# A change to a kernel

A Trainium2 kernel in raw Bass for eight cores. Each change is traced through the code before it is run; then its result is given, and at the end why.

## The inputs

From the reference program:

~~~python
kernel_name = 'mk_adj_preln_d2_adj_r2_8a7747'
~~~

The reference program's inputs, by name, type and shape, before any split over the cores:

~~~text
x: float32 [1354, 128]
adj: float32 [1354, 1354]
L0_gnn_weight: float32 [128, 128]
L0_gnn_bias: float32 [128]
L1_gnn_Wq: float32 [1024, 128]
L1_gnn_Wk: float32 [1024, 128]
L1_gnn_Wv: float32 [1024, 128]
L1_gnn_Wo: float32 [128, 1024]
~~~

## The kernel

This version passes the check below. Parts that the changes do not touch are left out, as marked.

~~~python
import struct
import concourse.bass as bass
from concourse import mybir
from contextlib import ExitStack
F32 = mybir.dt.float32
F16 = mybir.dt.float16
ALU = mybir.AluOpType
ACT = mybir.ActivationFunctionType
AX_X = mybir.AxisListType.X
N, D, H = 1354, 128, 8
P = 128
CORES = 8
C = D * H
HEADS = D // CORES
EXTRA = 96
TILES = -(-N // P)
FULL = N // TILES
ROWS = FULL + 1
LASTROW = FULL * TILES
PADN = TILES * P
ROWPAD = TILES * ROWS
LEADROWS = 11
OUTROWS = 170
MINE = 182
HALF = MINE // 2
BLOCKS = [(0, HALF), (HALF, MINE - 1 - HALF)]
STREAM = (MINE - 1) * D
OBLOCKS = OUTROWS + 1
FIRST_ROWS = 36
STORES = [(0, 0, FIRST_ROWS), (0, FIRST_ROWS, BLOCKS[0][1] - FIRST_ROWS), (1, 0, BLOCKS[1][1])]
Z = 4
ZW = D // Z
LN_EPS = 1e-5
LOWEST = -3e38
MIN_NORM = 1e-15
MAX_NORM = 1.0 - 0.004
ARTANH_CLIP = 1.0 - 2.0 ** -23
ARTANH_MAX_NORM = 3.1063029
SCALE = float(D) ** -0.5
BANK = 512
PAIRS = 422
POOLW_QUIET = 520
EDGES = (0, BANK, N - BANK, N)
ADDED = 120
LOWEST_ADDED = -60000.0
ADDED_AT = EDGES[2] - ADDED
EXP_COLS = [(a, b - a) for a, b in zip(EDGES, EDGES[1:])]
SUMW = 339
SUM_COLS = [(c * SUMW, min(SUMW, N - c * SUMW)) for c in range(4)]
SLOTS = 3
LAST_BLOCK, EDGE = divmod(D + (HEADS - 1) * N, D)
LAST_COLS = [(max(0, g * SLOTS * D - EDGE), min(N, (g + 1) * SLOTS * D - EDGE)) for g in range(4)]
LEAST_SUM = 1e-37
TWO_ONES = struct.unpack("<f", struct.pack("<2e", 1.0, 1.0))[0]
EXTRA_TILES = [(0, 5), (5, 10), (10, TILES)]
VROW = H + 1
LEAD = 4
EXPS_AFTER = ((6,), (2, 5, 6))
MAXIMA_AFTER = ((4,), (1, 3, 4))
EARLY_MAXIMA = 3
EXTRA_TURN = 3
V_TURN = 9
GROUPS = (0, P // 2)
SPLIT_ROWS = 4 * H
SCORE_ROWS = P // 2
MAX_ROWS = SCORE_ROWS - 1
WARM = (4, 2, 9, 8, 2, 0, 1)
LAG = 5
QUARTER = BANK // D
ROW_BANKS = [(b, QUARTER * b, min(QUARTER, TILES - QUARTER * b)) for b in range(-(-TILES // QUARTER))]
LAST_LAG = 2
QUIET = (HEADS - 1) * TILES - LEAD
OUT_ROWS = [HALF, LAST_BLOCK - HALF]
def stream_at(h):
    return LEADROWS * D + (h - 1) * N
def queries(h):
    return (0, N) if h else (N - EXTRA, EXTRA)
def order_of_maxima():
    order = [(h, s) for h in range(1, HEADS + 1) for s in range(TILES)]
    return order[:EXTRA_TURN] + [(0, 0)] + order[EXTRA_TURN:]
def max_tiles(h):
    return TILES if h else 1
def weighed_before(h):
    return len(EXTRA_TILES) + (h - 1) * TILES if h else 0
def parts_before(h):
    return len(EXTRA_TILES) + (h - 1) * 2 * TILES if h else 0
def lag_at(g):
    return max(LAST_LAG, LAG - max(0, g - QUIET + 1))
def sums_beside(h, i):
    g = (h - 1) * TILES + i
    return [(1 + n // TILES, n % TILES) for n in range(max(0, g - lag_at(g - 1)), g - lag_at(g) + 1)]
def sums_before(h):
    return 1 + (h - 1) * TILES if h else 0
def build_block(nc, x, x_mine, adj_t, adj_mine, w0_t, bias, carry, wqk, wv, wo, earlier, out):
    ctx = ExitStack()
    with ctx:
        def sb(name, shape, dt=F32):
            return ctx.enter_context(nc.sbuf_tensor(name, shape, dt))
        def ps(name, shape):
            return ctx.enter_context(nc.psum_tensor(name, shape, F32))
        def sem(name):
            return ctx.enter_context(nc.semaphore(name))
        q_split = nc.dram_tensor("q_split", (2 * H, STREAM), F16, kind="Internal").ap()
        k_split = nc.dram_tensor("k_split", (2 * H, STREAM), F16, kind="Internal").ap()
        pair_split = nc.dram_tensor("pair_split", (2 * H, STREAM // 2), F16, kind="Internal").ap()
        v_rows = nc.dram_tensor("v_rows", (STREAM, VROW), F32, kind="Internal").ap()
        o_cols = nc.dram_tensor("o_cols", (VROW, OBLOCKS * D), F32, kind="Internal").ap()
        adj_sb = sb("adj_sb", [P, TILES * N])
        adj = adj_sb[:].rearrange("p (t n) -> p t n", t=TILES)
        ring = sb("ring", [P, TILES * N])
        probs = [ring[:, t * N:(t + 1) * N] for t in range(TILES)]
        probs_extra = probs[TILES - 1][:, 0:TILES * EXTRA].rearrange("p (t u) -> p t u", u=EXTRA)
        ring_at = [0]
        def in_ring(words):
            ring_at[0] += words
            return ring[:, ring_at[0] - words:ring_at[0]]
# ... lines 117 to 150 left out
        adj_max = sb("adj_max", [P, TILES])
        key_weight = sb("key_weight", [P, TILES])
        top_max = sb("top_max", [P, 1])
        neg_top = sb("neg_top", [P, 1])
# ... lines 155 to 164 left out
        wpair_sb = sb("wpair_sb", [P, H, D // 2])
        diff = [sb(f"diff{b}", [P, PAIRS]) for b in range(2)]
        q_ops = [sb(f"q_ops{b}", [P, PADN], F16) for b in range(3)]
        k_ops = [sb(f"k_ops{b}", [P, PADN], F16) for b in range(3)]
        pair_ops = [sb(f"pair_ops{b}", [P, PAIRS], F16) for b in range(3)]
        v_sb = [sb(f"v_sb{b}", [P, TILES * VROW]) for b in range(2)]
        part_max = [sb(f"part_max{b}", [P, TILES, 2]) for b in range(2)]
        neg_max = [sb(f"neg_max{b}", [P, TILES], F16) for b in range(2)]
        o_sb = sb("o_sb", [P, SUMW])
        o_edge = sb("o_edge", [VROW, EDGE])
        o_last = sb("o_last", [P, SLOTS * D])
        last_sum = sb("last_sum", [P, 4, SLOTS])
        last_normed = sb("last_normed", [P, H, 4 * SLOTS])
        o_rows = [sb(f"o_rows{i}", [P, VROW, D]) for i in range(2)]
        recip_sum = sb("recip_sum", [P, 2, D])
        o_t = sb("o_t", [P, H, MINE])
        y_rows = mine_sup
        s_ps = ps("s_ps", [P, 4, BANK])
        t_ps = ps("t_ps", [P, 3, BANK])
        o_ps = ps("o_ps", [P, BANK])
        turn_ps = s_ps[:, 0:2, :].rearrange("p b (h r) -> p (b h) r", r=D)
        y_ps = [s_ps[:, 2, 0:D], t_ps[:, 1, 0:D]]
# ... lines 187 to 195 left out
        ident_set, pads_set, ones_set, o_pads_set = sem("ident_set"), sem("pads_set"), sem("ones_set"), sem("o_pads_set")
# ... lines 197 to 203 left out
        top_max_ready, neg_top_ready, v_weighted, key_weight_ready, ident_half_set, adj_scored, adj_high, adj_split, wpair_ready, table_loaded = sem("top_max_ready"), sem("neg_top_ready"), sem("v_weighted"), sem("key_weight_ready"), sem("ident_half_set"), sem("adj_scored"), sem("adj_high"), sem("adj_split"), sem("wpair_ready"), sem("table_loaded")
        e_ready = sem("e_ready")
        proj_done, high_done, low_done = sem("proj_done"), sem("high_done"), sem("low_done")
        qk_stored = [[sem(f"qk_stored{i}_{w}") for w in range(3)] for i in range(len(STORES))]
        v_stored = [sem(f"v_stored{i}") for i in range(len(STORES))]
        ops_loaded = [sem(f"ops_loaded{b}") for b in range(3)]
        v_loaded = [sem(f"v_loaded{b}") for b in range(2)]
        neg_max_placed = [sem(f"neg_max_placed{b}") for b in range(2)]
        diff_ready, relu_ready = sem("diff_ready"), sem("relu_ready")
        singles_ready, singles_maxed = sem("singles_ready"), sem("singles_maxed")
# ... lines 214 to 216 left out
        vec_probs, side_probs, pool_probs = sem("vec_probs"), sem("side_probs"), sem("pool_probs")
        tile_summed, sums_copied = sem("tile_summed"), sem("sums_copied")
        sums_stored = [sem(f"sums_stored{b}") for b in range(2)]
        o_early, o_loaded, recip_ready, normed = sem("o_early"), sem("o_loaded"), sem("recip_ready"), sem("normed")
        edge_placed, edge_added, last_turned, last_placed = sem("edge_placed"), sem("edge_added"), sem("last_turned"), sem("last_placed")
        o_turned, o_t_low, o_t_high, y_ready, y_added, out_stored = sem("o_turned"), sem("o_t_low"), sem("o_t_high"), sem("y_ready"), sem("y_added"), sem("out_stored")
        block = ctx.enter_context(nc.Block())
        PADS = 3 * 5 + 4
        def ops_of(h):
            return 8 * 16 * (h // 3 + 1)
        def placed_of(h):
            return 32 * (h // 2 + 1)
        def stored_of(h):
            return 64 * (h // 2 + 1) - (48 if h % 2 == 0 else 0)
        def after_tile(h, i):
            ahead, s = h + 1 + (i + LEAD) // TILES, (i + LEAD) % TILES
            return (ahead, s) if ahead <= HEADS else None
        def max_ps(m):
            first = m <= TILES
            return max_banks[m % 2 if first else 0], 2 if first or m == TILES + 1 else 1
        def pool_queries(h, i):
            return ADDED_AT if after_tile(h, i) else POOLW_QUIET
        def tile_before(h, i):
            g = (h - 1) * TILES + i - 1
            return (1 + g // TILES, g % TILES) if g >= 0 else None
        def tile_behind(h, i):
            g = (h - 1) * TILES + i + 1
            return (1 + g // TILES, g % TILES) if g < HEADS * TILES else None
        def pairs_beside(h, i):
            before = tile_before(h, i)
            return after_tile(*before) if before else None
        def sided_before(h, i):
            return max(0, (h - 1) * TILES + i - QUIET)
        MAXIMA = order_of_maxima()
        TURN = {tile: m for m, tile in enumerate(MAXIMA)}
        FIRST_MAXIMA = MAXIMA[:1 + TILES + LEAD]
        @block.sync
        def _(sp):
            sp.dma_start(x_rows[:], x.rearrange("(p t) d -> p t d", t=TILES)).then_inc(x_loaded, 16)
            sp.dma_start(w0_sb[:, 0:D], w0_t).then_inc(w0_loaded, 16)
            sp.dma_start(bias_b[:], bias.to_broadcast([P, D])).then_inc(bias_loaded, 16)
            sp.dma_start(adj_mine_sb, adj_mine.rearrange("(p t) r -> p t r", t=TILES)).then_inc(adj_mine_loaded, 16)
            sp.dma_start(mine_x[0:HALF, :, :], x_mine.rearrange("(s p) d -> p s d", s=2)).then_inc(mine_loaded, 16)
            sp.dma_start(carry_sb[:], carry.to_broadcast([P, 2 * Z])).then_inc(mine_loaded, 16)
            sp.dma_start(wqk_sb, wqk.rearrange("p (w h j) -> p w h j", w=2, h=H)).then_inc(w_loaded, 16)
            sp.dma_start(wv_sb, wv).then_inc(w_loaded, 16)
# ... lines 263 to 266 left out
            def load_operands(h):
                b, first = h % 3, stream_at(h)
                u0, n = queries(h)
                q_src = q_split[:, first + u0:first + u0 + n].unsqueeze(1).to_broadcast([2 * H, 2, n])
                if h == 1:
                    sp.wait_ge(qk_stored[0][0], 16)
                for g in GROUPS:
                    sp.dma_start(q_ops[b][g:g + SPLIT_ROWS, 0:n], q_src).then_inc(ops_loaded[b], 16)
                if h == 1:
                    sp.wait_ge(qk_stored[0][1], 16)
                for g in GROUPS:
                    for r in (g, g + 2 * H):
                        sp.dma_start(k_ops[b][r:r + 2 * H, 0:N], k_split[:, first:first + N]).then_inc(ops_loaded[b], 16)
                if h == 1:
                    sp.wait_ge(qk_stored[0][2], 16)
                for r in (0, 2 * H):
                    sp.dma_start(pair_ops[b][r:r + 2 * H, :], pair_split[:, first // 2:first // 2 + PAIRS]).then_inc(ops_loaded[b], 16)
            def load_v(h):
                b, first = h % 2, stream_at(h)
                src = v_rows[first:first + LASTROW, :].rearrange("(p t) c -> p (t c)", t=TILES)
                sp.dma_start(v_sb[b][0:FULL, :], src).then_inc(v_loaded[b], 16)
                sp.dma_start(v_sb[b][FULL:ROWS, 0:VROW], v_rows[first + LASTROW:first + N, :]).then_inc(v_loaded[b], 16)
            def place_neg_max(h):
                b, q = h % 2, q_ops[h % 3]
                for g in GROUPS:
                    row = slice(g + MAX_ROWS, g + SCORE_ROWS)
                    if h:
                        sp.dma_start(q[row, 0:ROWS * TILES], neg_max[b][0:ROWS, :]).then_inc(neg_max_placed[b], 16)
                    else:
                        sp.dma_start(q[row, 0:EXTRA], neg_max[b][0:EXTRA, 0:1]).then_inc(neg_max_placed[b], 16)
            def store_sums(h):
                b = h % 2
                if h:
                    for c, (c0, w) in enumerate(SUM_COLS):
                        at = D + (h - 1) * N + c0
                        sp.dma_start(o_cols[:, at:at + w], o_sb[32 * c:32 * c + VROW, 0:w]).then_inc(sums_stored[b], 16)
                else:
                    sp.dma_start(o_cols[:, D - EXTRA:D], o_sb[0:VROW, 0:EXTRA]).then_inc(sums_stored[b], 16)
            v_by_row = v_rows.rearrange("(r j) c -> r (j c)", j=D)
            def store_qk(i):
                k, p0, n = STORES[i]
                r0 = BLOCKS[k][0] + p0
                for w, (arr, width) in enumerate(((q_split, D), (k_split, D), (pair_split, D // 2))):
                    sp.wait_ge(low_done, 5 * k + min(2 * w + 2, 5))
                    sp.dma_start(arr[:, r0 * width:(r0 + n) * width].rearrange("r (p j) -> p r j", j=width),
                                 stage[k][w][p0:p0 + n, :, :]).then_inc(qk_stored[i][w], 16)
            def store_v(i):
                k, p0, n = STORES[i]
                r0 = BLOCKS[k][0] + p0
                sp.wait_ge(high_done, 7 * (k + 1))
                sp.dma_start(v_by_row[r0:r0 + n, :], v_stage[k][p0:p0 + n, :]).then_inc(v_stored[i], 16)
# ... lines 318 to 334 left out
                sp.wait_ge(v_stored[i], 16)
            for h in range(1, HEADS + 1):
                sp.wait_ge(shifted_ready, parts_before(h))
                if h + 2 <= HEADS:
                    load_operands(h + 2)
                if h + 1 <= HEADS:
                    sp.wait_ge(tile_summed, sums_before(h))
                    load_v(h + 1)
                sp.wait_ge(sums_copied, h)
                store_sums(h - 1)
                if h + 1 <= HEADS:
                    sp.wait_ge(neg_max_ready, h + 2)
                    place_neg_max(h + 1)
                blocks = o_cols.rearrange("c (b j) -> b c j", j=D)
                if h == HEADS - 1:
                    sp.wait_ge(o_pads_set, 1)
                    for early in (HEADS - 4, HEADS - 3):
                        sp.wait_ge(sums_stored[early % 2], stored_of(early))
                    sp.dma_start(o_rows[0][0:1, :, D - EXTRA:D], blocks[0:1, :, D - EXTRA:D]).then_inc(o_early, 16)
                    sp.dma_start(o_rows[0][1:HALF, :, :], blocks[1:HALF, :, :]).then_inc(o_early, 16)
                elif h == HEADS:
                    c0, w = SUM_COLS[3]
                    sp.dma_start(o_edge[:], o_sb[96:96 + VROW, w - EDGE:w]).then_inc(edge_placed, 16)
                    for early in (HEADS - 2, HEADS - 1):
                        sp.wait_ge(sums_stored[early % 2], stored_of(early))
                    sp.dma_start(o_rows[1][0:OUT_ROWS[1], :, :], blocks[HALF:LAST_BLOCK, :, :]).then_inc(o_loaded, 16)
            sp.wait_ge(y_added, 1)
            sp.dma_start(out[0:HALF - LEADROWS, :], y_rows[LEADROWS:HALF, 0, :]).then_inc(out_stored, 16)
            sp.wait_ge(y_added, 2)
            sp.dma_start(out[HALF - LEADROWS:OUTROWS, :], y_rows[0:OUTROWS + LEADROWS - HALF, 1, :]).then_inc(out_stored, 16)
            sp.wait_ge(out_stored, 32)
        @block.gpsimd
        def _(pool):
            nc.gpsimd.memset(ident[:], 0.0).then_inc(ident_set, 1)
            pool.wait_ge(ident_set, 1)
            nc.gpsimd.affine_select(out=ident[:], in_=ident[:], compare_op=ALU.not_equal, fill=1.0,
                                    base=0, pattern=[[-1, P]], channel_multiplier=1).then_inc(ident_set, 1)
            pool.wait_ge(ident_set, 2)
            nc.gpsimd.memset(o_rows[0][:], 1.0).then_inc(o_pads_set, 1)
            nc.gpsimd.memset(stat[:], 1.0).then_inc(stat_set, 1)
            for k in range(2):
                nc.gpsimd.memset(v_stage[k][:].rearrange("p (j k) -> p j k", k=VROW)[:, :, H], 1.0).then_inc(ones_set, 1)
            pool.wait_ge(ones_set, 2)
            nc.gpsimd.memset(ones_row[:], 1.0).then_inc(ones_set, 1)
            pool.wait_ge(ones_set, 3)
            pads = [buf[:, N:PADN] for buf in k_ops] + [buf[:].bitcast(F32) for buf in q_ops + pair_ops] + [buf[:] for buf in v_sb + part_max]
            for part in pads:
                nc.gpsimd.memset(part, 0.0).then_inc(pads_set, 1)
            pool.wait_ge(xt_ready, len(ROW_BANKS))
            pool.wait_ge(w_loaded, 32)
            nc.gpsimd.tensor_tensor(wpair_sb[:], wqk_sb[:, 1, :, 1::2], wqk_sb[:, 1, :, 0::2], ALU.subtract).then_inc(wpair_ready, 1)
            pool.wait_ge(wpair_ready, 1)
            for i, g in enumerate(GROUPS):
                pool.wait_ge(pads_set, len(pads) + 3 * i)
                for buf in k_ops:
                    nc.gpsimd.memset(buf[g + SPLIT_ROWS:g + 2 * SPLIT_ROWS, 0:N].bitcast(F32), TWO_ONES).then_inc(pads_set, 1)
            pool.wait_ge(pads_set, PADS)
            nc.gpsimd.tensor_scalar(ident_half[:], ident[:], 1.0, None, ALU.mult).then_inc(ident_half_set, 1)
            tt, ts = nc.gpsimd.tensor_tensor, nc.gpsimd.tensor_scalar
            A = slice(0, ROWS)
            def split_adj(t):
                pool.wait_ge(adj_loaded[t // 4], 16)
                score, high, low = adj_score[t % 2][A, :], adj_halves[A, t, 0:ADDED], adj_halves[A, t, ADDED:2 * ADDED]
                ts(score, adj[A, t, ADDED_AT:EDGES[2]], adj_max[A, t:t + 1], 2.0 / SCALE, ALU.subtract, ALU.mult).then_inc(adj_scored, 1)
                pool.wait_ge(adj_scored, 2 * t + 1)
                ts(score, score, LOWEST_ADDED, None, ALU.max).then_inc(adj_scored, 1)
                pool.wait_ge(adj_scored, 2 * t + 2)
                ts(high, score, 1.0, None, ALU.mult).then_inc(adj_high, 1)
                pool.wait_ge(adj_high, t + 1)
                tt(low, score, high, ALU.subtract).then_inc(adj_split, 1)
            for t in range(TILES):
                pool.wait_ge(adj_max_ready, t + 1)
                ts(adj_shift[A, t:t + 1], adj_max[A, t:t + 1], -2.0, None, ALU.mult).then_inc(adj_shift_ready, 1)
                if t >= EARLY_MAXIMA:
                    split_adj(t - EARLY_MAXIMA)
            for t in range(TILES - EARLY_MAXIMA, TILES):
                split_adj(t)
            nc.gpsimd.memset(o_t[:], 0.0).then_inc(o_pads_set, 1)
            pool.wait_ge(adj_split, TILES)
            pool.wait_ge(e_ready, TILES)
            def weigh_v(h):
                pool.wait_ge(v_loaded[h % 2], 32 * (h // 2 + 1))
                rows = v_sb[h % 2][A, 0:TILES * VROW].rearrange("p (t c) -> p t c", c=VROW)
                tt(rows, rows, key_weight[A, :].unsqueeze(2).to_broadcast([ROWS, TILES, VROW]), ALU.mult).then_inc(v_weighted, 1)
            pool.wait_ge(key_weight_ready, 1)
            for h in range(2):
                weigh_v(h)
            for h in range(1, HEADS + 1):
                for t in range(TILES):
                    if t == V_TURN and h < HEADS:
                        weigh_v(h + 1)
                    pool.wait_ge(exp_done, parts_before(h) + 2 * t + 1)
                    cols = slice(0, pool_queries(h, t))
                    tt(probs[t][A, cols], probs[t][A, cols], adj[A, t, cols], ALU.mult).then_inc(pool_probs, 1)
        A = slice(0, ROWS)
        M = slice(0, HALF)
        def st(name, n=TILES):
            return stat[A, at_stat[name], 0:n]
        def own(name):
            return own_stat[M, at_own[name], :]
        B = TILES + 1
        def bank_of(k, c):
            return proj_bank[c if k == 0 else c % 4]
        def high_rows(c):
            r, n = 4 * (c % 2), 4 if c < 4 else H
            return slice(r, r + n) if c < 2 else slice(2 * r, 2 * (r + n), 2)
        def low_rows(c):
            r, n = 4 * (c % 2), 4 if c < 4 else H
            return slice(H + r, H + r + n) if c < 2 else slice(2 * r + 1, 2 * (r + n), 2)
# ... lines 444 to 446 left out
        def _(act):
            asked = [0]
            def answer(dst, src, func):
                asked[0] += 1
                act.wait_ge(stat_ready, asked[0])
                nc.scalar.activation(dst, src, func).then_inc(stat_done, 1)
            def load_table(func):
                act.wait_ge(ones_set, 3)
                nc.scalar.activation(table_scratch[:], ones_row[0:1, 0:1], func).then_inc(table_loaded, 1)
            def exp_adj(t):
                act.wait_ge(adj_shift_ready, t + 1)
                for cols in (slice(0, ADDED_AT), slice(EDGES[2], N)):
                    ins = nc.scalar.activation(adj[A, t, cols], adj[A, t, cols], ACT.Exp, bias=adj_shift[A, t:t + 1], scale=2.0)
                ins.then_inc(e_ready, 1)
# ... lines 461 to 465 left out
            def square_bank(b, t0, n):
                act.wait_ge(mx_ready, b + 1)
                nc.scalar.activation(square[A, t0:t0 + n, :], t_ps[A, b, 0:n * D].rearrange("p (t d) -> p t d", d=D),
                                     ACT.Square).then_inc(mx_squared, 1)
# ... lines 470 to 501 left out
            def high_part(k, c):
                n = BLOCKS[k][1]
                act.wait_ge(proj_done, 7 * k + c + 1)
                src = bank_of(k, c)[0:n, :]
                if c < 5:
                    w = c // 2
                    dst = stage[k][w][0:n, high_rows(c), :]
                    src = src.rearrange("p (h j) -> p h j", j=D if c < 4 else D // 2)
                else:
                    dst = v_stage[k][0:n, (c - 5) * 64 * VROW:(c - 4) * 64 * VROW].rearrange("p (j k) -> p j k", k=VROW)[:, :, 0:H]
                    src = src.rearrange("p (j k) -> p j k", k=H)
                nc.scalar.activation(dst, src, ACT.Copy).then_inc(high_done, 1)
            def relu_diff(h, s):
                m = TURN[h, s]
                act.wait_ge(diff_ready, m + 1)
                if m >= 2:
                    act.wait_ge(pairs_maxed, m - 1)
                nc.scalar.activation(diff[m % 2][:], max_ps(m)[0][0], ACT.Relu).then_inc(relu_ready, 1)
            act.wait_ge(ones_set, 2)
            exps = [0]
            def next_exp():
                if exps[0] < TILES:
                    exp_adj(exps[0])
                    exps[0] += 1
# ... lines 526 to 530 left out
            def copy_turned(i):
                act.wait_ge(o_pads_set, 2)
                act.wait_ge(wo_loaded, 32)
                act.wait_ge(o_turned, i + 1)
                n, at = OUT_ROWS[i], LEADROWS + i * HALF
                nc.scalar.activation(o_t[:, :, at:at + n], turn_ps[:, :, 0:n], ACT.Copy, scale=earlier_sb[:, 1:2]).then_inc(o_t_low, 1)
            for u, (h, s) in enumerate(FIRST_MAXIMA):
                relu_diff(h, s)
                if u < TILES:
                    next_exp()
                if u == TILES + 1:
# ... lines 542 to 545 left out
                    act.wait_ge(adj_max_ready, TILES)
                    nc.scalar.activation(key_weight[A, :], adj_max[A, :], ACT.Exp, bias=neg_top[A], scale=2.0).then_inc(key_weight_ready, 1)
                    for c, (t0, t1) in enumerate(EXTRA_TILES):
                        act.wait_ge(shifted_ready, c + 1)
                        nc.scalar.activation(probs_extra[A, t0:t1, :], t_ps[A, c, 0:(t1 - t0) * EXTRA].rearrange("p (t u) -> p t u", u=EXTRA),
                                             ACT.Exp, scale=SCALE).then_inc(exp_done, 1)
            for h in range(1, HEADS + 1):
                for i in range(TILES):
                    if h >= 2:
                        act.wait_ge(tile_summed, sums_before(h - 1) + i + 1)
                    elif i == TILES - 1:
                        act.wait_ge(tile_summed, 1)
                    act.wait_ge(shifted_ready, parts_before(h) + 2 * i + 1)
                    nc.scalar.activation(probs[i][A, 0:EDGES[2]], pair_ps[A, 0:EDGES[2]], ACT.Exp, scale=SCALE).then_inc(exp_done, 1)
                    if after_tile(h, i):
                        relu_diff(*after_tile(h, i))
# ... lines 562 to 566 left out
            copy_turned(1)
            act.wait_ge(tile_summed, sums_before(HEADS + 1))
            act.wait_ge(edge_added, 1)
            nc.scalar.activation(o_last[:], o_ps[:, 0:SLOTS * D], ACT.Copy).then_inc(sums_copied, 1)
        @block.vector
        def _(dve):
            steps = [0]
            asked = [0]
            def link(ins):
                steps[0] += 1
                ins.then_inc(dve_step, 1)
                dve.wait_ge(dve_step, steps[0])
            def ask(ins):
                asked[0] += 1
                ins.then_inc(stat_ready, 1)
            def answered():
                dve.wait_ge(stat_done, asked[0])
# ... lines 584 to 605 left out
            link(ts(st("var"), st("m2"), 1.0 / D, LN_EPS, ALU.mult, ALU.add))
            dve.wait_ge(rows_ready, len(ROW_BANKS))
            for t in range(TILES):
                ins = stt(out=square[A, t, :], in0=centred[A, t, :], scalar=0.0, in1=centred[A, t, :], op0=ALU.max, op1=ALU.mult,
# ... lines 610 to 676 left out
            for b, t0, n in ROW_BANKS[:-1]:
                tt(xt[A, t0:t0 + n, 0:D], t_ps[A, b, 0:n * D].rearrange("p (t d) -> p t d", d=D),
                   st("c1")[:, t0:t0 + n].unsqueeze(2).to_broadcast([ROWS, n, D]), ALU.mult).then_inc(xt_ready, 1)
            def adj_maximum(t):
                dve.wait_ge(adj_loaded[t // 4], 16)
                nc.vector.reduce_max(adj_max[A, t:t + 1], adj[A, t, :], AX_X).then_inc(adj_max_ready, 1)
            tiles_maxed = [0]
            def next_maximum():
                if tiles_maxed[0] < TILES:
                    adj_maximum(tiles_maxed[0])
                    tiles_maxed[0] += 1
# ... lines 688 to 735 left out
            def low_part(k, c):
                n = BLOCKS[k][1]
                dve.wait_ge(high_done, 7 * k + c + 1)
                part = stage[k][c // 2]
                tt(part[0:n, low_rows(c), :], bank_of(k, c)[0:n, :].rearrange("p (h j) -> p h j", j=D if c < 4 else D // 2),
                   part[0:n, high_rows(c), :], ALU.subtract).then_inc(low_done, 1)
# ... lines 742 to 747 left out
            def single_maximum(h, s):
                m = TURN[h, s]
                dve.wait_ge(singles_ready, m + 1)
                nc.vector.reduce_max(part_max[h % 2][:, s, 1:2], max_ps(m)[0][2], AX_X).then_inc(singles_maxed, 1)
            def pair_maximum(h, s):
                m = TURN[h, s]
                dve.wait_ge(evens_ready, m + 1)
                dve.wait_ge(relu_ready, m + 1)
                d = diff[m % 2][:]
                nc.vector.tensor_tensor_reduce(out=d, in0=max_ps(m)[0][1], in1=d, scale=1.0, scalar=LOWEST, op0=ALU.add, op1=ALU.max,
                                               accum_out=part_max[h % 2][:, s, 0:1]).then_inc(pairs_maxed, 1)
            def join_parts(h):
                b, n = h % 2, max_tiles(h)
                dve.wait_ge(singles_maxed, TURN[h, n - 1] + 1)
                dve.wait_ge(pairs_maxed, TURN[h, n - 1] + 1)
                if h >= 2:
                    dve.wait_ge(neg_max_placed[b], placed_of(h - 2))
                nc.vector.tensor_reduce(neg_max[b][:, 0:n], part_max[b][:, 0:n, :], AX_X, ALU.max, negate=True).then_inc(neg_max_ready, 1)
            def side_product(h, t):
                dve.wait_ge(exp_done, parts_before(h) + 2 * t + 1)
                cols = slice(POOLW_QUIET, ADDED_AT)
                tt(probs[t][A, cols], probs[t][A, cols], adj[A, t, cols], ALU.mult).then_inc(side_probs, 1)
            def third_product(h, t):
                dve.wait_ge(exp_done, parts_before(h) + 2 * (t + 1))
                c0, w = EXP_COLS[2]
                tt(probs[t][A, c0:c0 + w], third_ps[(h * TILES + t) % 2][A, 0:w], adj[A, t, c0:c0 + w], ALU.mult).then_inc(vec_probs, 1)
            def copy_sums(h):
                dve.wait_ge(tile_summed, sums_before(h + 1))
                if h >= 1:
                    dve.wait_ge(sums_stored[(h - 1) % 2], stored_of(h - 1))
                nc.vector.tensor_copy(o_sb[:], o_ps[:, 0:SUMW]).then_inc(sums_copied, 1)
            def recip_sums(i):
                dve.wait_ge(o_loaded if i else o_early, 16 if i else 32)
                n = OUT_ROWS[i]
                recip(recip_sum[0:n, i, :], o_rows[i][0:n, H, :]).then_inc(recip_ready, 1)
            def normalise(i):
                dve.wait_ge(recip_ready, i + 1)
                n = OUT_ROWS[i]
                part = o_rows[i][0:n, 0:H, :]
                tt(part, part, recip_sum[0:n, i, :].unsqueeze(1).to_broadcast([n, H, D]), ALU.mult).then_inc(normed, 1)
            def copy_turned(i):
                dve.wait_ge(o_t_low, i + 1)
                n, at = OUT_ROWS[i], LEADROWS + i * HALF - 1
                stt(out=o_t[:, :, at:at + n], in0=turn_ps[:, :, 0:n], scalar=earlier_sb[:, 0:1], in1=o_t[:, :, at:at + n],
                    op0=ALU.mult, op1=ALU.add).then_inc(o_t_high, 1)
            def add_residual(i):
                dve.wait_ge(y_ready, i + 1)
                tt(y_rows[M, i, :], mine_x[M, i, :], y_ps[i][M, :], ALU.add).then_inc(y_added, 1)
            for u, (h, s) in enumerate(FIRST_MAXIMA[:1 + TILES]):
# ... lines 797 to 802 left out
                elif u == 5:
                    dve.wait_ge(top_turned, 1)
                    nc.vector.tensor_reduce(top_one[:], adj_ps[0:1, 0:ROWS], AX_X, ALU.max, negate=True).then_inc(top_found, 1)
                elif u == 7:
                    dve.wait_ge(top_spread, 1)
# ... lines 808 to 810 left out
            def first_lead(first, last):
                for h, s in FIRST_MAXIMA[first:last]:
                    single_maximum(h, s)
                    pair_maximum(h, s)
            first_lead(1 + TILES, 2 + TILES)
            dve.wait_ge(e_ready, TILES)
            for c, (t0, t1) in enumerate(EXTRA_TILES):
                dve.wait_ge(exp_done, c + 1)
                part = probs_extra[A, t0:t1, :]
                tt(part, part, adj[A, t0:t1, N - EXTRA:N], ALU.mult).then_inc(vec_probs, 1)
            first_lead(2 + TILES, len(FIRST_MAXIMA))
            for h in range(1, HEADS + 1):
                for i in range(TILES):
                    ahead, pairs, before = after_tile(h, i), pairs_beside(h, i), tile_before(h, i)
                    if before:
                        third_product(*before)
                    if i == (LAG if h < HEADS else LAST_LAG) - 1:
                        copy_sums(h - 1)
                    if ahead:
                        single_maximum(*ahead)
                    if pairs:
                        pair_maximum(*pairs)
                        if pairs[1] == TILES - 1:
                            join_parts(pairs[0])
# ... lines 835 to 859 left out
        def _(pe):
            mm = nc.tensor.matmul
            def warm(n):
                for i in range(n):
                    mm(adj_ps, ident[:], o_rows[0][:].rearrange("p c j -> p (c j)")[:, 0:BANK], start=True, stop=True)
# ... lines 865 to 922 left out
            def max_queries(h, s, g):
                rows = slice(g, g + MAX_ROWS)
                return q_ops[h % 3][rows, s::TILES] if h else q_ops[0][rows, 0:P]
            def diff_scores(h, s):
                m = TURN[h, s]
                if s == 0:
                    pe.wait_ge(ops_loaded[h % 3], ops_of(h))
                (diff_ps, _, _), ago = max_ps(m)
                if m >= ago:
                    pe.wait_ge(relu_ready, m - ago + 1)
                else:
                    pe.wait_ge(low_done, 5 * (m + 1))
                    pe.wait_ge(high_done, 7 * (m + 1))
                mm(diff_ps, max_queries(h, s, GROUPS[0]), pair_ops[h % 3][0:MAX_ROWS, :], start=True, stop=True).then_inc(diff_ready, 1)
            def single_scores(h, s):
                m = TURN[h, s]
                (_, _, single_ps), ago = max_ps(m)
                if m >= ago:
                    pe.wait_ge(singles_maxed, m - ago + 1)
                g = GROUPS[1]
                mm(single_ps, max_queries(h, s, g), k_ops[h % 3][g:g + MAX_ROWS, 2 * PAIRS:N], start=True, stop=True).then_inc(singles_ready, 1)
            def even_scores(h, s):
                m = TURN[h, s]
                (_, even_ps, _), ago = max_ps(m)
                if m >= ago:
                    pe.wait_ge(pairs_maxed, m - ago + 1)
                g = GROUPS[1]
                mm(even_ps, max_queries(h, s, g), k_ops[h % 3][g:g + MAX_ROWS, 0:2 * PAIRS:2], start=True, stop=True).then_inc(evens_ready, 1)
            def shifted_third(h, t, c):
                b = h % 2
                if t == 0 and c == 0:
                    pe.wait_ge(neg_max_placed[b], placed_of(h))
                if c == 0:
                    pe.wait_ge(exp_done, len(EXTRA_TILES) if h == 1 and t == 0 else parts_before(h) + 2 * t - 1)
                elif c == 2 and (h > 1 or t >= 2):
                    pe.wait_ge(vec_probs, weighed_before(h) + t - 1)
                c0, w = EXP_COLS[c]
                bank = third_ps[(h * TILES + t) % 2] if c == 2 else t_ps[:, c, :]
                rows = slice(GROUPS[c == 1], GROUPS[c == 1] + SCORE_ROWS)
                ins = mm(bank[:, 0:w], k_ops[h % 3][rows, t::TILES], q_ops[h % 3][rows, c0:c0 + w], start=True, stop=c != 1)
                if c == 2:
                    ins.then_inc(shifted_ready, 1)
            def add_adjacency(h, t):
                if h == 1:
                    pe.wait_ge(ident_half_set, 1)
                    pe.wait_ge(adj_split, t + 1)
                c0, w = EXP_COLS[1]
                for part in range(2):
                    ins = mm(t_ps[:, 1, ADDED_AT - c0:w], ident_half[0:ROWS, :], adj_halves[0:ROWS, t, part * ADDED:(part + 1) * ADDED],
                             start=False, stop=part == 1)
                ins.then_inc(shifted_ready, 1)
            def weighted_sum(h, t):
                b = h % 2
                if t == 0:
                    pe.wait_ge(v_weighted, h + 1)
                    pe.wait_ge(sums_copied, h)
                pe.wait_ge(vec_probs, weighed_before(h) + t + 1)
                if not after_tile(h, t):
                    pe.wait_ge(side_probs, sided_before(h, t) + 1)
                pe.wait_ge(pool_probs, (h - 1) * TILES + t + 1)
                cols = [(c0, w, 0) for c0, w in SUM_COLS] if h < HEADS else [(c0, c1 - c0, 0 if c0 else EDGE) for c0, c1 in LAST_COLS]
                for c, (c0, w, at) in enumerate(cols):
                    ins = mm(o_ps[32 * c:32 * c + VROW, at:at + w], v_sb[b][0:ROWS, t * VROW:(t + 1) * VROW],
                             probs[t][0:ROWS, c0:c0 + w], start=t == 0, stop=t == TILES - 1)
                ins.then_inc(tile_summed, 1)
            def extra_scores():
                pe.wait_ge(relu_ready, 1 + TILES)
                pe.wait_ge(singles_maxed, 1 + TILES)
                pe.wait_ge(pairs_maxed, 1 + TILES)
                pe.wait_ge(low_done, 5 * len(BLOCKS))
                pe.wait_ge(high_done, 7 * len(BLOCKS))
                pe.wait_ge(neg_max_placed[0], placed_of(0))
                for c, (t0, t1) in enumerate(EXTRA_TILES):
                    for t in range(t0, t1):
                        ins = mm(t_ps[:, c, (t - t0) * EXTRA:(t - t0 + 1) * EXTRA], k_ops[0][0:SCORE_ROWS, t::TILES], q_ops[0][0:SCORE_ROWS, 0:EXTRA],
                                 start=True, stop=True)
                    ins.then_inc(shifted_ready, 1)
            def extra_sum(c):
                if c == 0:
                    pe.wait_ge(v_weighted, 1)
                pe.wait_ge(vec_probs, c + 1)
                for t in range(*EXTRA_TILES[c]):
                    ins = mm(o_ps[0:VROW, 0:EXTRA], v_sb[0][0:ROWS, t * VROW:(t + 1) * VROW], probs_extra[0:ROWS, t, :],
                             start=t == 0, stop=t == TILES - 1)
                if c == len(EXTRA_TILES) - 1:
                    ins.then_inc(tile_summed, 1)
            def turn_sums(i):
                pe.wait_ge(normed, i + 1)
                if i:
                    pe.wait_ge(o_t_low, i)
                    pe.wait_ge(o_t_high, i)
                n = OUT_ROWS[i]
                for h in range(H):
                    ins = nc.tensor.transpose(turn_ps[:, h, 0:n], o_rows[i][0:n, h, :], ident[0:n, 0:n])
                ins.then_inc(o_turned, 1)
            def weigh_output(i, first, last):
                pe.wait_ge(wo_loaded, 32)
                pe.wait_ge(o_t_low, i + 1)
                pe.wait_ge(o_t_high, i + 1)
                for h in range(first, last):
                    ins = mm(y_ps[i][0:HALF, :], o_t[:, h, i * HALF:(i + 1) * HALF], wo_sb[:, h, :], start=h == 0, stop=h == H - 1)
                if last == H:
                    ins.then_inc(y_ready, 1)
            pe.wait_ge(pads_set, PADS)
            for u, (h, s) in enumerate(FIRST_MAXIMA):
                if u == len(FIRST_MAXIMA) - 1:
# ... lines 1029 to 1038 left out
                if u == 4:
                    pe.wait_ge(top_max_ready, 1)
                    nc.tensor.transpose(adj_ps[0:1, 0:ROWS], top_max[0:ROWS, :], ident[0:ROWS, 0:ROWS]).then_inc(top_turned, 1)
                elif u == 6:
                    pe.wait_ge(ones_set, 3)
                    pe.wait_ge(top_found, 1)
                    mm(adj_ps[:, P:P + 1], ones_row[:], top_one[:], start=True, stop=True).then_inc(top_spread, 1)
            for h in range(1, HEADS + 1):
                for i in range(TILES):
# ... lines 1048 to 1068 left out
            turn_sums(1)
            for t in range(TILES - LAST_LAG, TILES):
                weighted_sum(HEADS, t)
            pe.wait_ge(edge_placed, 16)
            mm(o_ps[0:VROW, 0:EDGE], ident[0:VROW, 0:VROW], o_edge[:], start=True, stop=True).then_inc(edge_added, 1)
            pe.wait_ge(exp_done, parts_before(HEADS + 1))
            pe.wait_ge(sums_copied, HEADS + 1)
            for k in range(SLOTS):
                ins = nc.tensor.transpose(t_ps[:, 0, k * P:(k + 1) * P], o_last[:, k * P:(k + 1) * P], ident[:])
            ins.then_inc(last_turned, 1)
            pe.wait_ge(last_placed, 1)
            weigh_output(1, 0, H)
def kernel(x, adj, L0_gnn_weight, L0_gnn_bias, L1_gnn_Wq, L1_gnn_Wk, L1_gnn_Wv, L1_gnn_Wo):
# ... lines 1082 to 1084 left out
    x, adj = np.asarray(x), np.asarray(adj)
    adj_t, x_pad = np.zeros((PADN, N), dtype=np.float32), np.zeros((PADN, D), dtype=np.float32)
    adj_t[:N], x_pad[:N] = adj.T, x
    wv = np.asarray(L1_gnn_Wv).T.reshape(D, D, H)
    wo = np.asarray(L1_gnn_Wo).reshape(D, D, H).transpose(1, 2, 0)
    def by_head(w):
        return np.asarray(w).reshape(D, H, D).transpose(2, 1, 0)
# ... lines 1092 to 1113 left out
    args = [nc.dram_tensor(n, a.shape, F32, kind="ExternalInput").ap() for n, a in in_maps[0].items()]
    out = nc.dram_tensor("out", (OUTROWS, D), F32, kind="ExternalOutput").ap()
# ... lines 1116 to 1120 left out
~~~

## The check

Each version is built for the chip and then run in the instruction-level simulator with its race detector on. The run must end, and the outputs must be finite and agree with the reference within bounds. A version can fail by a data race, a semaphore race, a deadlock, NaN or inf, wrong values, a read of memory that it has not written, or a refusal by the build. The simulator fills memory that was never written with NaN and refuses most reads of bytes that still belong to an earlier tile. The race detector takes semaphore waits and drains, with what follows from them, as order. Queue order serves between TensorE's matmuls and transposes, except in the row-tile case below; on another engine it does not order a compute instruction's write after an earlier compute instruction's read, whatever the distance. It also counts as data races, when nothing orders them, two engines on one PSUM bank and 32-partition quadrant, reads included; two matmuls from different row tiles of one tiling mode into one bank and quadrant; and two Pool instructions in which different Q7 cores both read or both write the same 16 partitions, the cores being counted from each operand's start partition. A wait on an engine's compute instruction covers its earlier compute instructions. Most reads of SBUF or PSUM bytes last written under another tensor's name are refused, padding included.

## Change 1, to the kernel above

~~~diff
--- before.py
+++ after.py
@@ -54,6 +54,9 @@
 TWO_ONES = struct.unpack("<f", struct.pack("<2e", 1.0, 1.0))[0]
 EXTRA_TILES = [(0, 5), (5, 10), (10, TILES)]
 VROW = H + 1
+SHARED = 3
+VWIDE = SHARED * VROW
+SUM_GROUPS = ((0,), (1, 2, 3), (4, 5, 6), (7, 8, 9), (10, 11, 12), (13, 14), (15,), (16,))
 LEAD = 4
 EXPS_AFTER = ((6,), (2, 5, 6))
 MAXIMA_AFTER = ((4,), (1, 3, 4))
@@ -89,6 +92,12 @@
 def sums_beside(h, i):
     g = (h - 1) * TILES + i
     return [(1 + n // TILES, n % TILES) for n in range(max(0, g - lag_at(g - 1)), g - lag_at(g) + 1)]
+def group_of(h):
+    return next(g for g, heads in enumerate(SUM_GROUPS) if h in heads)
+def sum_place(h):
+    return VROW * ((h - 1) % SHARED)
+def ends_group(h):
+    return SUM_GROUPS[group_of(h)][-1] == h
 def sums_before(h):
     return 1 + (h - 1) * TILES if h else 0
 def build_block(nc, x, x_mine, adj_t, adj_mine, w0_t, bias, carry, wqk, wv, wo, earlier, out):
@@ -168,6 +177,7 @@
         k_ops = [sb(f"k_ops{b}", [P, PADN], F16) for b in range(3)]
         pair_ops = [sb(f"pair_ops{b}", [P, PAIRS], F16) for b in range(3)]
         v_sb = [sb(f"v_sb{b}", [P, TILES * VROW]) for b in range(2)]
+        v_ops = [sb(f"v_ops{b}", [P, TILES * VWIDE]) for b in range(SHARED)]
         part_max = [sb(f"part_max{b}", [P, TILES, 2]) for b in range(2)]
         neg_max = [sb(f"neg_max{b}", [P, TILES], F16) for b in range(2)]
         o_sb = sb("o_sb", [P, SUMW])
@@ -221,13 +231,13 @@
         edge_placed, edge_added, last_turned, last_placed = sem("edge_placed"), sem("edge_added"), sem("last_turned"), sem("last_placed")
         o_turned, o_t_low, o_t_high, y_ready, y_added, out_stored = sem("o_turned"), sem("o_t_low"), sem("o_t_high"), sem("y_ready"), sem("y_added"), sem("out_stored")
         block = ctx.enter_context(nc.Block())
-        PADS = 3 * 5 + 4
+        PADS = 3 * 6 + 4
         def ops_of(h):
             return 8 * 16 * (h // 3 + 1)
-        def placed_of(h):
+        def neg_placed_of(h):
             return 32 * (h // 2 + 1)
-        def stored_of(h):
-            return 64 * (h // 2 + 1) - (48 if h % 2 == 0 else 0)
+        def stored_of(g):
+            return sum(16 * (len(SUM_COLS) * len(SUM_GROUPS[k]) if k else 1) for k in range(g % 2, g + 1, 2))
         def after_tile(h, i):
             ahead, s = h + 1 + (i + LEAD) // TILES, (i + LEAD) % TILES
             return (ahead, s) if ahead <= HEADS else None
@@ -294,12 +304,13 @@
                         sp.dma_start(q[row, 0:ROWS * TILES], neg_max[b][0:ROWS, :]).then_inc(neg_max_placed[b], 16)
                     else:
                         sp.dma_start(q[row, 0:EXTRA], neg_max[b][0:EXTRA, 0:1]).then_inc(neg_max_placed[b], 16)
-            def store_sums(h):
-                b = h % 2
-                if h:
-                    for c, (c0, w) in enumerate(SUM_COLS):
-                        at = D + (h - 1) * N + c0
-                        sp.dma_start(o_cols[:, at:at + w], o_sb[32 * c:32 * c + VROW, 0:w]).then_inc(sums_stored[b], 16)
+            def store_sums(g):
+                b = g % 2
+                if g:
+                    for k, h in enumerate(SUM_GROUPS[g]):
+                        for c, (c0, w) in enumerate(SUM_COLS):
+                            at, row = D + (h - 1) * N + c0, 32 * c + VROW * k
+                            sp.dma_start(o_cols[:, at:at + w], o_sb[row:row + VROW, 0:w]).then_inc(sums_stored[b], 16)
                 else:
                     sp.dma_start(o_cols[:, D - EXTRA:D], o_sb[0:VROW, 0:EXTRA]).then_inc(sums_stored[b], 16)
             v_by_row = v_rows.rearrange("(r j) c -> r (j c)", j=D)
@@ -338,24 +349,25 @@
                 if h + 2 <= HEADS:
                     load_operands(h + 2)
                 if h + 1 <= HEADS:
-                    sp.wait_ge(tile_summed, sums_before(h))
+                    sp.wait_ge(v_weighted, h)
                     load_v(h + 1)
-                sp.wait_ge(sums_copied, h)
-                store_sums(h - 1)
+                if ends_group(h - 1):
+                    sp.wait_ge(sums_copied, group_of(h - 1) + 1)
+                    store_sums(group_of(h - 1))
                 if h + 1 <= HEADS:
                     sp.wait_ge(neg_max_ready, h + 2)
                     place_neg_max(h + 1)
                 blocks = o_cols.rearrange("c (b j) -> b c j", j=D)
                 if h == HEADS - 1:
                     sp.wait_ge(o_pads_set, 1)
-                    for early in (HEADS - 4, HEADS - 3):
+                    for early in (group_of(HEADS - 7) - 1, group_of(HEADS - 7)):
                         sp.wait_ge(sums_stored[early % 2], stored_of(early))
                     sp.dma_start(o_rows[0][0:1, :, D - EXTRA:D], blocks[0:1, :, D - EXTRA:D]).then_inc(o_early, 16)
                     sp.dma_start(o_rows[0][1:HALF, :, :], blocks[1:HALF, :, :]).then_inc(o_early, 16)
                 elif h == HEADS:
                     c0, w = SUM_COLS[3]
                     sp.dma_start(o_edge[:], o_sb[96:96 + VROW, w - EDGE:w]).then_inc(edge_placed, 16)
-                    for early in (HEADS - 2, HEADS - 1):
+                    for early in (group_of(HEADS - 1) - 1, group_of(HEADS - 1)):
                         sp.wait_ge(sums_stored[early % 2], stored_of(early))
                     sp.dma_start(o_rows[1][0:OUT_ROWS[1], :, :], blocks[HALF:LAST_BLOCK, :, :]).then_inc(o_loaded, 16)
             sp.wait_ge(y_added, 1)
@@ -377,7 +389,7 @@
             pool.wait_ge(ones_set, 2)
             nc.gpsimd.memset(ones_row[:], 1.0).then_inc(ones_set, 1)
             pool.wait_ge(ones_set, 3)
-            pads = [buf[:, N:PADN] for buf in k_ops] + [buf[:].bitcast(F32) for buf in q_ops + pair_ops] + [buf[:] for buf in v_sb + part_max]
+            pads = [buf[:, N:PADN] for buf in k_ops] + [buf[:].bitcast(F32) for buf in q_ops + pair_ops] + [buf[:] for buf in v_sb + v_ops + part_max]
             for part in pads:
                 nc.gpsimd.memset(part, 0.0).then_inc(pads_set, 1)
             pool.wait_ge(xt_ready, len(ROW_BANKS))
@@ -414,8 +426,11 @@
             pool.wait_ge(e_ready, TILES)
             def weigh_v(h):
                 pool.wait_ge(v_loaded[h % 2], 32 * (h // 2 + 1))
+                if h >= SHARED:
+                    pool.wait_ge(tile_summed, sums_before(h - SHARED + 1))
                 rows = v_sb[h % 2][A, 0:TILES * VROW].rearrange("p (t c) -> p t c", c=VROW)
-                tt(rows, rows, key_weight[A, :].unsqueeze(2).to_broadcast([ROWS, TILES, VROW]), ALU.mult).then_inc(v_weighted, 1)
+                placed = v_ops[(h - 1) % SHARED][A, :].rearrange("p (t c) -> p t c", c=VWIDE)[:, :, sum_place(h):sum_place(h) + VROW]
+                tt(placed, rows, key_weight[A, :].unsqueeze(2).to_broadcast([ROWS, TILES, VROW]), ALU.mult).then_inc(v_weighted, 1)
             pool.wait_ge(key_weight_ready, 1)
             for h in range(2):
                 weigh_v(h)
@@ -761,7 +776,7 @@
                 dve.wait_ge(singles_maxed, TURN[h, n - 1] + 1)
                 dve.wait_ge(pairs_maxed, TURN[h, n - 1] + 1)
                 if h >= 2:
-                    dve.wait_ge(neg_max_placed[b], placed_of(h - 2))
+                    dve.wait_ge(neg_max_placed[b], neg_placed_of(h - 2))
                 nc.vector.tensor_reduce(neg_max[b][:, 0:n], part_max[b][:, 0:n, :], AX_X, ALU.max, negate=True).then_inc(neg_max_ready, 1)
             def side_product(h, t):
                 dve.wait_ge(exp_done, parts_before(h) + 2 * t + 1)
@@ -771,10 +786,10 @@
                 dve.wait_ge(exp_done, parts_before(h) + 2 * (t + 1))
                 c0, w = EXP_COLS[2]
                 tt(probs[t][A, c0:c0 + w], third_ps[(h * TILES + t) % 2][A, 0:w], adj[A, t, c0:c0 + w], ALU.mult).then_inc(vec_probs, 1)
-            def copy_sums(h):
-                dve.wait_ge(tile_summed, sums_before(h + 1))
-                if h >= 1:
-                    dve.wait_ge(sums_stored[(h - 1) % 2], stored_of(h - 1))
+            def copy_sums(g):
+                dve.wait_ge(tile_summed, sums_before(SUM_GROUPS[g][-1] + 1))
+                if g >= 1:
+                    dve.wait_ge(sums_stored[(g - 1) % 2], stored_of(g - 1))
                 nc.vector.tensor_copy(o_sb[:], o_ps[:, 0:SUMW]).then_inc(sums_copied, 1)
             def recip_sums(i):
                 dve.wait_ge(o_loaded if i else o_early, 16 if i else 32)
@@ -824,8 +839,8 @@
                     ahead, pairs, before = after_tile(h, i), pairs_beside(h, i), tile_before(h, i)
                     if before:
                         third_product(*before)
-                    if i == (LAG if h < HEADS else LAST_LAG) - 1:
-                        copy_sums(h - 1)
+                    if i == (LAG if h < HEADS else LAST_LAG) - 1 and ends_group(h - 1):
+                        copy_sums(group_of(h - 1))
                     if ahead:
                         single_maximum(*ahead)
                     if pairs:
@@ -951,7 +966,7 @@
             def shifted_third(h, t, c):
                 b = h % 2
                 if t == 0 and c == 0:
-                    pe.wait_ge(neg_max_placed[b], placed_of(h))
+                    pe.wait_ge(neg_max_placed[b], neg_placed_of(h))
                 if c == 0:
                     pe.wait_ge(exp_done, len(EXTRA_TILES) if h == 1 and t == 0 else parts_before(h) + 2 * t - 1)
                 elif c == 2 and (h > 1 or t >= 2):
@@ -972,18 +987,21 @@
                              start=False, stop=part == 1)
                 ins.then_inc(shifted_ready, 1)
             def weighted_sum(h, t):
-                b = h % 2
+                heads = SUM_GROUPS[group_of(h)]
+                alone = len(heads) == 1
+                at_v, rows = (t * VWIDE + sum_place(h), VROW) if alone else (t * VWIDE, VROW * len(heads))
                 if t == 0:
                     pe.wait_ge(v_weighted, h + 1)
-                    pe.wait_ge(sums_copied, h)
+                    if h == heads[0]:
+                        pe.wait_ge(sums_copied, group_of(h))
                 pe.wait_ge(vec_probs, weighed_before(h) + t + 1)
                 if not after_tile(h, t):
                     pe.wait_ge(side_probs, sided_before(h, t) + 1)
                 pe.wait_ge(pool_probs, (h - 1) * TILES + t + 1)
                 cols = [(c0, w, 0) for c0, w in SUM_COLS] if h < HEADS else [(c0, c1 - c0, 0 if c0 else EDGE) for c0, c1 in LAST_COLS]
                 for c, (c0, w, at) in enumerate(cols):
-                    ins = mm(o_ps[32 * c:32 * c + VROW, at:at + w], v_sb[b][0:ROWS, t * VROW:(t + 1) * VROW],
-                             probs[t][0:ROWS, c0:c0 + w], start=t == 0, stop=t == TILES - 1)
+                    ins = mm(o_ps[32 * c:32 * c + rows, at:at + w], v_ops[(h - 1) % SHARED][0:ROWS, at_v:at_v + rows],
+                             probs[t][0:ROWS, c0:c0 + w], start=t == 0 and h == heads[0], stop=t == TILES - 1 and h == heads[-1])
                 ins.then_inc(tile_summed, 1)
             def extra_scores():
                 pe.wait_ge(relu_ready, 1 + TILES)
@@ -991,7 +1009,7 @@
                 pe.wait_ge(pairs_maxed, 1 + TILES)
                 pe.wait_ge(low_done, 5 * len(BLOCKS))
                 pe.wait_ge(high_done, 7 * len(BLOCKS))
-                pe.wait_ge(neg_max_placed[0], placed_of(0))
+                pe.wait_ge(neg_max_placed[0], neg_placed_of(0))
                 for c, (t0, t1) in enumerate(EXTRA_TILES):
                     for t in range(t0, t1):
                         ins = mm(t_ps[:, c, (t - t0) * EXTRA:(t - t0 + 1) * EXTRA], k_ops[0][0:SCORE_ROWS, t::TILES], q_ops[0][0:SCORE_ROWS, 0:EXTRA],
@@ -1002,7 +1020,7 @@
                     pe.wait_ge(v_weighted, 1)
                 pe.wait_ge(vec_probs, c + 1)
                 for t in range(*EXTRA_TILES[c]):
-                    ins = mm(o_ps[0:VROW, 0:EXTRA], v_sb[0][0:ROWS, t * VROW:(t + 1) * VROW], probs_extra[0:ROWS, t, :],
+                    ins = mm(o_ps[0:VROW, 0:EXTRA], v_ops[-1][0:ROWS, t * VWIDE + sum_place(0):t * VWIDE + sum_place(0) + VROW], probs_extra[0:ROWS, t, :],
                              start=t == 0, stop=t == TILES - 1)
                 if c == len(EXTRA_TILES) - 1:
                     ins.then_inc(tile_summed, 1)
@@ -1072,7 +1090,7 @@
             pe.wait_ge(edge_placed, 16)
             mm(o_ps[0:VROW, 0:EDGE], ident[0:VROW, 0:VROW], o_edge[:], start=True, stop=True).then_inc(edge_added, 1)
             pe.wait_ge(exp_done, parts_before(HEADS + 1))
-            pe.wait_ge(sums_copied, HEADS + 1)
+            pe.wait_ge(sums_copied, len(SUM_GROUPS))
             for k in range(SLOTS):
                 ins = nc.tensor.transpose(t_ps[:, 0, k * P:(k + 1) * P], o_last[:, k * P:(k + 1) * P], ident[:])
             ins.then_inc(last_turned, 1)
~~~

### Trace

1. Hunks in order.
   - Constants: SHARED=3, VWIDE=27, and SUM_GROUPS, which covers heads 0..16 in 8 groups. Helpers `group_of`, `sum_place`, `ends_group`.
   - New SBUF `v_ops`, three of [128, 297] fp32. PADS goes from 19 to 22. `placed_of` is renamed and `stored_of` now takes a group.
   - SP: `store_sums` by group, `load_v` gated on `v_weighted`, and the early waits of `o_rows` by group.
   - Pool: `v_ops` is memset, and `weigh_v` writes into `v_ops`.
   - DVE: `copy_sums` by group.
   - PE: `weighted_sum` writes up to 27 rows per quadrant and accumulates across heads; `extra_sum` reads `v_ops[-1]`; the final wait becomes `len(SUM_GROUPS)`.

2. Numbers: TILES=11, ROWS=124, HEADS=16, LAST_BLOCK=159, EDGE=86. `SUM_COLS` widths are 339, 339, 339, 337.

3. Pads count. The list holds 3 k_ops, 6 q/pair, 2 v_sb, 3 v_ops and 2 part_max, 16 in all. Two rounds of three memsets give 22, and `PADS = 3 * 6 + 4` is 22. The in-loop waits are 16 and 19, matching what was issued. SP lines before the loop that may wait on `pads_set` are left out.

4. Do the heads land in their rows? `v_ops[(h - 1) % 3]` pairs with `sum_place(h) = 9*((h-1)%3)`, so buffer b only ever receives columns 9b..9b+8 of each 27. Head 0 gives (-1)%3=2, place 18, in `v_ops[-1]`, which is what `extra_sum` reads. All other columns stay 0 from the memset, which `pool.wait_ge(pads_set, PADS)` orders before `weigh_v`. Heads 1, 2, 3 use rows 0, 9, 18. Heads 13, 14 use rows 0, 9 with 18 columns. Head 15 is alone: `at_v = t*27+18`, 9 columns, output row 32c. Head 16 is alone at place 0. Correct.

5. Padding row 123: tiles 1..10 of `v_sb` there are zero and tile 0 is loaded by `load_v`. The product writes all of rows 0..123 in the place. The inputs are the same as in the in-place form.

6. Accumulation bits. For group (1,2,3), `start` is true only at h=1, t=0, once for each c. Each output of 27 partitions at 32c lies in its own quadrant, so each `first_mm` clears only its own, as the Trainium skill's PSUM page says of a bank × written quadrants. Head 1 writes all 27 rows × w columns, zeros in rows 9..26. Head 2 at t=0 has start false and finds the bits set, so it adds. Its zero columns add 0 to head 1's rows. Does another start in o_ps fall between? `extra_sum` is group 0 and is finished, and `edge_added` comes after the last head's sums. The sums stay intact. K=124 spans all row groups, so there are no mixed row tiles.

7. PE against copy. `if h == heads[0]: pe.wait_ge(sums_copied, group_of(h))`: head 1 needs 1, head 4 needs 2, head 16 needs 7. DVE copies at h=1,4,7,10,13,15,16, seven copies for groups 0..6. Could a copy meet a running sum? It waits `sums_before(last+1)`; for h=4 that is 34, all of heads 0..3. Head 4's first matmul waits for that copy. ACT's `o_last` copy makes 8, and the PE's final wait is 8. No bank conflict.

8. Does the lag still allow the copy? At h=4, i=4 the PE issues sum n=g-5, which is (3,10), and head 4's first sum comes at i=5. At h=16, i=1, `LAST_LAG` holds as before. No cycle appears.

9. Reuse of `o_sb`. `copy_sums(g)` waits `stored_of(g-1)`: values for g=0..6 are 16, 192, 208, 384, 400, 512, 464. DMAs issued: 4 per head at 16 each, so 192 for three heads, 128 for two, 64 for one. Parity 0: 16, +192=208, +192=400, +64=464. Parity 1: 192, 384, 512. These match. Can later increments satisfy a wait? Group g+2's stores follow copy g+2, hence copy g+1, which waited for group g's full count. No mixing.

10. Early `o_rows` loads. At h=15 the waits are groups 2 and 3 (208, 384). Blocks 0..90 end at column 11648, and (11648-128)/1354=8.51, so heads through 9 are needed; groups 0..3 hold them. At h=16 the waits are groups 5 and 6. Blocks 91..158 end at 20352, 14.9 heads, so head 15 is the last. Its store precedes the wait. `o_edge` reads `o_sb[96:105]`, where head 15 alone sits at offset 0. Closed.

11. `v_sb` reuse. `load_v(h+1)` overwrites head h-1's buffer after `v_weighted >= h`, that is `weigh_v(0..h-1)`. Pool is now the only engine reading v_sb in the changed code. Since `weigh_v(h-1)` waited on `v_loaded`, the earlier load is ordered too.

12. `v_ops` reuse. `weigh_v(h)` waits `sums_before(h-2)`: h=3 waits 1 (head 0 used buffer 2), h=4 waits 12 (head 1), h=16 waits 144, which is heads 0..13 (13 used buffer 0). That is exactly the last reader. Cycle question: Pool at iteration h waits on sums of head h-2, and from Pool those need only its earlier products and `v_weighted` of h-2. SP's load of head h+1 needs `weigh_v(h-1)`, from Pool iteration h-2. No circle.

13. Waits removed: SP's per-head `tile_summed` and `sums_copied`, PE's per-head `sums_copied`, and DVE's per-head `tile_summed` and `sums_stored` in `copy_sums`. Does anything lean on them? `load_operands(h+2)` replaces head h-1's operands after `shifted_ready >= parts_before(h)`, and the max matmuls on them were issued earlier on PE. `place_neg_max(h+1)` writes row 63 or 127 of head h-2's old buffer, covered by the same wait. Its semaphore is ordered by `join_parts` waiting on head h-1's placement and by PE having consumed it. The new gates do not rely on the removed ones.

14. Operand rules: Pool `tt` touches SBUF only, partitions start at 0 for all three operands, so each Q7 core stays on its own slice. Output bases 0/32/64/96 with 27 rows fit a column tile. Stale o_ps rows 9..26 in `o_last` are finite, mostly sums from earlier groups; the lines consuming the transposed result are left out.

15. Space: `v_ops` adds 3564 bytes per partition. Several buffers are left out, so the total cannot be formed. Uses of the old names in unseen lines cannot be checked either.

16. Weighing: no fault follows from the printed lines. The riskiest new access is Pool overwriting `v_ops` while PE may still read it, closed by `pool.wait_ge(tile_summed, sums_before(h - SHARED + 1))`; next is cross-head accumulation, closed by `start=t == 0 and h == heads[0]`. The forecast is a pass, with leftover risk in space and unseen lines.

Verdict before the run: it passes the check (chance of passing: 86 in 100).

### Result

The version passed the check. It also gave the right result on a Trainium2 chip.

## Why change 1 passed

A near version failed with a data race:

~~~text
RaceCondition: Serialization hazard (Pool instruction with Q7 core 0 writing SBUF partitions 96-111 then Pool instruction with Q7 core 6 writing SBUF partitions 96-111): the earlier instruction is Pool instruction #35 and engine Pool is only synchronized with Pool instructions through #32 when the current instruction issues; two Q7 cores both reading, or both writing, the same 16 SBUF partitions at the same time can corrupt data and hang the Pool engine (seen on trn2 hardware). Make the Pool engine wait for the earlier instruction's completion before it issues the current one.
Earlier instruction:
[cut]
~~~

From that version to this one:

~~~diff
--- before.py
+++ after.py
@@ -232,5 +232,5 @@
         o_turned, o_t_low, o_t_high, y_ready, y_added, out_stored = sem("o_turned"), sem("o_t_low"), sem("o_t_high"), sem("y_ready"), sem("y_added"), sem("out_stored")
         block = ctx.enter_context(nc.Block())
-        PADS = 3 * 5 + 4
+        PADS = 3 * 6 + 4
         def ops_of(h):
             return 8 * 16 * (h // 3 + 1)
~~~

The change adds three `v_ops` buffers to the `pads` list, so the Pool engine issues 16 memsets there instead of 13. `len(pads) + 3 * i` adjusts itself (16, then 19), but `PADS` is typed by hand. With two rounds of three `k_ops` memsets the total is 22, and `PADS = 3 * 6 + 4` gives 22.

The near version kept 19. Its `pool.wait_ge(pads_set, PADS)` then covered only the first 19 memsets and left the last round open. That round has g = 64 and writes partitions 96 to 127, so core 0 writes 96-111. The next compute instruction, `ident_half[:]`, starts at partition 0, so core 6 writes 96-111. This is the reported pair: the cores and partitions agree, and #35 against a wait through #32 is exactly three memsets short. The deciding rule is that two cores may not both write the same 16 partitions unordered, as the message says, the cores being counted from each operand's start partition, as the check states.

`pe.wait_ge(pads_set, PADS)` uses the same constant, so at 19 it would not cover the ones in `k_ops` rows 96 to 127 either; that consequence was not run. Before the change, 13 + 6 = 19 protected the same instructions.

Reuse of `v_ops` is held separately by the `tile_summed` wait in `weigh_v`.

The trace in hindsight. The forecast was right. Step 3 decided it: it recounted 3 + 6 + 2 + 3 + 2 = 16 pads plus six memsets against `PADS = 3 * 6 + 4`. It did not say what a short count would expose, and step 16 ranked other accesses as riskiest. Steps 3, 14 and 15 name left-out lines: unseen `pads_set` waits, the readers of the transposed result, and the SBUF total. The pass settles that the build finds space and that the unseen uses of renamed helpers are sound in this version. The correct chip result agrees on values.

To carry over. When a change adds buffers to a list whose memsets increment a semaphore, recount every hand-typed total waited on. Then check whether any uncovered Pool instruction and a later one start at different partitions and so have different Q7 cores both read or both write the same 16 partitions.
